# A change to a kernel

A Trainium2 kernel in raw Bass. Each change is traced through the code before it is run; then its result is given, and at the end why.

## The inputs

From the reference program:

~~~python
kernel_name = 'mk_vit_tower_d1_tok_img2048_r4_9c4b92'
~~~

The reference program's inputs, by name, type and shape:

~~~text
x: float32 [16, 192, 64, 2]
L0_tok_log_dt: float32 [192]
L0_tok_B_ri: float32 [192, 64, 2]
L0_tok_inv_A_real: float32 [192, 64]
L0_tok_A_imag: float32 [192, 64]
L0_attn_qk_w: float32 [512, 512]
L0_attn_vg_w: float32 [1024, 512]
L0_attn_o_w: float32 [512, 512]
L0_attn_a_w: float32 [16, 512]
L0_attn_b_w: float32 [16, 512]
L0_attn_b_bias: float32 [16]
L0_attn_beta_bias: float32 [16]
L0_attn_A_log: float32 [16]
L0_attn_dt_bias: float32 [16]
L0_attn_q_conv_w: float32 [256, 1, 4]
L0_attn_k_conv_w: float32 [256, 1, 4]
L0_attn_v_conv_w: float32 [512, 1, 4]
L0_ffn_gate_up_packed: int32 [2816, 64]
L0_ffn_gate_up_scales: float16 [4, 2816]
L0_ffn_down_packed: int32 [512, 176]
L0_ffn_down_scales: float16 [11, 512]
~~~

## The kernel

This version passes the check below. Parts that the changes do not touch are left out, as marked.

~~~python
import math
from contextlib import ExitStack
import concourse.bass as bass
from concourse import mybir
F32 = mybir.dt.float32
F16 = mybir.dt.float16
I32 = mybir.dt.int32
ALU = mybir.AluOpType
ACT = mybir.ActivationFunctionType
X = mybir.AxisListType.X
P = 128
B = 16
T = 192
C = 512
N = 64
H = 16
DK = 16
DV = 32
TC = 16
NCH = T // TC
TOK = TC * B
TT = P // B
NT = TOK // P
KC = C // P
TAPS = 4
HIST = (TAPS - 1) * B
QKV = 2 * H * DK + H * DV
NM = QKV // P
ROW = 2 * DK + DV + 2
FF = 1408
KF = FF // P
G = 128
NA, NB1, NB0 = KC, 8, 16
NJ = NA + NB1 + NB0
TWO_PI_INV = float(1.0 / (2.0 * math.pi))
ROUND = 1.5 * 2.0 ** 23
C1 = 6.28125
C2 = float(2.0 * math.pi - C1)
PI_SAFE = 3.1415925
EPS_LN = 1e-5
LN2_HIGH = 0.693359375
LN2_LOW = math.log(2.0) - LN2_HIGH
SETUP_ANGLES = 15 + 3 * 23
EPS_L2 = 1e-6
EPS_O = float(2.0 ** -23)
EPS_Y = 1e-6
NQK = 2 * H * DK
SIGN_EEM = -0x72000000
DOWN_PIECES = ((0, 5), (5, 10), (10, KF))
B_STEPS = 42
C_STEPS = 20
R_STEPS = 3 + 10 * TC
CODE_SCALE = 2.0 ** 14
def program(nc, ins, out):
    ctx = ExitStack()
    def sb(name, shape, dt=F32):
        return ctx.enter_context(nc.sbuf_tensor(name, shape, dt))
    def sem(name):
        return ctx.enter_context(nc.semaphore(name))
    with ctx:
# ... lines 61 to 71 left out
        wgu = sb("wgu", [P, KC, 2 * FF])
        wdn = sb("wdn", [P, KF, C])
        taps = sb("taps", [P, NM, TAPS])
        brow = sb("brow", [P, 4, H])
        state = sb("state", [P, 2, 2, DV * DK])
        cb = sb("cb", [P, NM, HIST + TOK])
        bstat = sb("bstat", [P, 32])
        cstat = sb("cstat", [P, 32])
        ab = sb("ab", [P, 3, NT, 2 * H])
        ob = sb("ob", [P, 3, NT, H])
        ps = ctx.enter_context(nc.psum_tensor("ps", [P, 8, 512], F32))
        words = 21300
        arena = sb("arena", [P, words])
        def carve(start=0):
            at = [start]
            def take(*shape):
                size = math.prod(shape)
                a = arena[:, at[0]:at[0] + size]
                at[0] += size
                assert at[0] <= words, at[0]
                if len(shape) == 2:
                    a = a.rearrange("p (a b) -> p a b", b=shape[1])
                if len(shape) == 3:
                    a = a.rearrange("p (a b c) -> p a b c", b=shape[1], c=shape[2])
                return a
            take.at = at
            return take
        take = carve()
        cc = take(14, T)
# ... lines 101 to 114 left out
        take = carve()
        cv = take(NM, TOK)
        pk = take(NT, H, ROW)
        xn = take(NT, C)
        sq = xn
        gt = take(NT, C)
        take = carve(max(ab_end, take.at[0]))
        x1, x2 = take(TC, B), take(TC, B)
        htok = take(NT, C)
        xT = take(KC, TOK)
        hT = xT.rearrange("p k (t c) -> p k t c", c=B)
        rp = take(2, TC, ROW)
        ro = take(2, TC, DV)
        prod, prodq = (take(2 * DV * DK).rearrange("p (g v d) -> p g v d", g=2, d=DK) for _ in range(2))
        mem, delta, nbd = take(2, DV), take(2, DV), take(2, TC)
        on, oT = take(NT, C), take(KC, TOK)
        x2n, x2T = on, oT
        res = take(NT, C)
        sg = take(2, TOK)
        hid = take(KF, TOK)
        gtc = hid[:, 0:4, :].rearrange("p (j a) n -> p j (a n)", j=NT)
        const_in, packed_in, dve_setup, act_setup, decoded, ready = (sem(n) for n in "const_in packed_in dve_setup act_setup decoded ready".split())
        x_in, a_dve, a_ang, a_trig, a_ops, a_h, a_hT, a_tok, a_htok = (sem("a_" + n) for n in "x dve ang trig ops h hT tok htok".split())
        b_dve, b_stats, b_rstd, b_scale, b_xn, b_xTp, b_xT = (sem("b_" + n) for n in "dve stats rstd scale xn xTp xT".split())
        b_qkv, b_cb, b_conv, b_silu, b_g, b_gt, b_ab = (sem("b_" + n) for n in "qkv cb conv silu g gt ab".split())
        b_z, b_e, b_one, b_ln, b_dec, b_exp, b_tr, b_pk, b_ss, b_rn, b_rows = (sem("b_" + n) for n in "z e one ln dec exp tr pk ss rn rows".split())
        b_pkout, b_hout, b_gout = sem("b_pkout"), sem("b_hout"), sem("b_gout")
        r_in, r_dve, r_pool, r_out = (sem("r_" + n) for n in "in dve pool out".split())
        c_oin, c_hin, c_gin, c_sq, c_dve, c_ms, c_rn, c_yo, c_on, c_oTp, c_oT = (sem("c_" + n) for n in "oin hin gin sq dve ms rn yo on oTp oT".split())
        c_att, c_stats, c_rstd, c_scale, c_x2, c_x2p, c_x2T = (sem("c_" + n) for n in "att stats rstd scale x2 x2p x2T".split())
        c_gu, c_sg, c_hid, c_down, c_sy, c_var, c_ry, c_res, c_out = (sem("c_" + n) for n in "gu sg hid down sy var ry res out".split())
        pkd = nc.dram_tensor("pk_scratch", (T, B * H, ROW), F32, kind="Internal").ap()
        od = nc.dram_tensor("o_scratch", (T, B * H, DV), F32, kind="Internal").ap()
        hd = nc.dram_tensor("h_scratch", (T * B, C), F32, kind="Internal").ap()
        gd = nc.dram_tensor("g_scratch", (T * B, C), F32, kind="Internal").ap()
        block = ctx.enter_context(nc.Block())
        N_CONST = 8 + 1 + 4 + 7 + 4
        def chunks(eng, body):
            for i in range(3):
                body(i, i if i < NCH else None, i - 1 if i >= 1 else None, i - 2 if i >= 2 else None)
            with eng.Fori(3, NCH) as i:
                body(i, i, i - 1, i - 2)
            for i in (NCH, NCH + 1):
                body(i, None, i - 1 if i == NCH else None, i - 2)
        @block.sync
        def _(sp):
# ... lines 161 to 165 left out
            def spread(dst, src, n):
                sp.dma_start(dst, src.rearrange("(o n) -> o n", o=1).to_broadcast([P, n])).then_inc(const_in, 16)
# ... lines 168 to 175 left out
            def load_codes(at, width, words, scale_row):
                sp.dma_start(packed[:, at:at + width], words.unsqueeze(1).to_broadcast([16, 8, width])).then_inc(packed_in, 16)
                sp.dma_start(scales[:, at:at + width], scale_row.to_broadcast([P, width])).then_inc(packed_in, 16)
# ... lines 179 to 187 left out
            def body(i, ab_, r, c):
                def tile_rows(x, j):
                    return bass.ds(x * TOK + j * P, P)
                if ab_ is not None:
                    sp.wait_ge(a_ops, 3 * ab_)
                    for half in (slice(0, N), slice(N, P)):
                        sp.dma_start(x1[half], ins["xr"][:, bass.ds(ab_ * TC, TC), :]).then_inc(x_in, 16)
                        sp.dma_start(x2[half], ins["xi"][:, bass.ds(ab_ * TC, TC), :]).then_inc(x_in, 16)
                if c is not None:
                    sp.wait_ge(r_pool, 5 * TC * c + 5 * TC)
                    for g in range(2):
                        sp.dma_start(od[bass.ds(c * TC, TC), g * P:g * P + P, :].rearrange("t q v -> q t v"), ro[:, g]).then_inc(r_out, 16)
                if r is not None:
                    sp.wait_ge(b_pkout, 16 * NT * r + 16 * NT)
                    for g in range(2):
                        sp.dma_start(rp[:, g], pkd[bass.ds(r * TC, TC), g * P:g * P + P, :].rearrange("t q x -> q t x")).then_inc(r_in, 16)
                if c is not None:
                    sp.wait_ge(c_out, 16 * TC * c)
                    for j in range(NT):
                        sp.wait_ge(b_hout, 16 * NT * c + 16 * NT)
                        sp.dma_start(res[:, j, :], hd[tile_rows(c, j), :]).then_inc(c_hin, 16)
                    for j in range(NT):
                        sp.wait_ge(b_gout, 16 * NT * c + 16 * NT)
                        sp.dma_start(gtc[:, j, :], gd[tile_rows(c, j), :]).then_inc(c_gin, 16)
                    sp.wait_ge(r_out, 32 * c + 32)
                    for j in range(NT):
                        sp.dma_start(on[:, j, :], od[bass.ds(c * TC + j * TT, TT)].rearrange("t (b h) v -> (t b) (h v)", b=B)).then_inc(c_oin, 16)
                if ab_ is not None:
                    for j in range(NT):
                        sp.wait_ge(a_htok, NT * ab_ + j + 1)
                        sp.dma_start(hd[tile_rows(ab_, j), :], htok[:, j, :]).then_inc(b_hout, 16)
                    for j in range(NT):
                        sp.wait_ge(b_gt, NT * ab_ + j + 1)
                        sp.dma_start(gd[tile_rows(ab_, j), :], gt[:, j, :]).then_inc(b_gout, 16)
                def rows_out():
                    for j in range(NT):
                        sp.wait_ge(b_rows, NT * ab_ + j + 1)
                        sp.dma_start(pkd[bass.ds(ab_ * TC + j * TT, TT)].rearrange("t (b h) x -> (t b) (h x)", b=B),
                                     pk[:, j].rearrange("p h x -> p (h x)")).then_inc(b_pkout, 16)
                if ab_ is not None:
                    rows_out()
                if c is not None:
                    for j in range(NT):
                        sp.wait_ge(c_res, NT * c + j + 1)
                        for t in range(TT):
                            sp.dma_start(out[:, bass.ds(c * TC + (j * TT + t), 1), :].rearrange("b t l -> (b t) l"),
                                         res[t * B:t * B + B, j, :]).then_inc(c_out, 16)
            chunks(sp, body)
# ... lines 236 to 238 left out
            sp.wait_ge(b_pkout, 16 * NT * NCH)
            sp.wait_ge(r_out, 32 * NCH)
        @block.vector
        def _(dve):
            n = [0]
            def step(i):
                n[0] += 1
                i.then_inc(dve_setup, 1)
                dve.wait_ge(dve_setup, n[0])
# ... lines 248 to 250 left out
            def exact_exp(dst, src, k, r, bits):
                step(dve.tensor_scalar(k, src, 1.0 / math.log(2.0), 126.0, ALU.mult, ALU.min))
                step(dve.tensor_scalar(k, k, -126.0, ROUND, ALU.max, ALU.add))
                step(dve.tensor_scalar(k, k, -ROUND, None, ALU.add))
# ... lines 255 to 280 left out
            step(dve.tensor_scalar(c_, t2, 0.5, math.pi / 2, ALU.mult, ALU.add))
            step(dve.tensor_scalar(c_, c_, PI_SAFE, None, ALU.min))
            assert n[0] == SETUP_ANGLES
            step(dve.tensor_scalar(t1, rho[:], -18.0, 1.0 / 32, ALU.max, ALU.mult))
# ... lines 285 to 323 left out
            def decode(width, dst, landed):
                dve.wait_ge(packed_in, landed)
                step(dve.tensor_scalar(codes[:, 0:width], packed[:, 0:width], shift[:, 0:1], 3, ALU.logical_shift_left, ALU.arith_shift_right))
                step(dve.tensor_scalar(codes[:, 0:width], codes[:, 0:width], SIGN_EEM, None, ALU.bitwise_and))
                dve.scalar_tensor_tensor(dst, values[:, 1:2 * width:2], CODE_SCALE, scales[:, 0:width], ALU.mult, ALU.mult).then_inc(decoded, 1)
# ... lines 329 to 337 left out
            def body(i, ab_, r, c):
                count = {}
                def chain(s, x, per):
                    count[s] = [0, per]
                    def step(i):
                        count[s][0] += 1
                        i.then_inc(s, 1)
                        dve.wait_ge(s, x * per + count[s][0])
                    return step
                def newton(step, y, v, tmp):
                    step(dve.tensor_tensor(tmp, y, y, ALU.mult))
                    step(dve.tensor_tensor(tmp, tmp, v, ALU.mult))
                    step(dve.tensor_scalar(tmp, tmp, -0.5, 1.5, ALU.mult, ALU.add))
                    step(dve.tensor_tensor(y, y, tmp, ALU.mult))
                def stats(step, stat, src, made):
                    for j in range(NT):
                        step(dve.bn_stats(stat[:, 6 * j:6 * j + 6], src[:, j, :]))
                    for j in range(NT):
                        dve.memset(stat[:, 31:32], 0.0)
                        step(dve.bn_aggr(stat[:, 12 + 2 * j:14 + 2 * j], stat[:, 6 * j:6 * j + 6]))
                    dve.tensor_scalar(stat[:, 16:18], stat[:, 13:16:2], EPS_LN, None, ALU.add).then_inc(made, 1)
                def scales_of(step, stat, rstd, x, made):
                    dve.wait_ge(rstd, 2 * x + 2)
                    newton(step, stat[:, 18:20], stat[:, 16:18], stat[:, 20:22])
                    dve.scalar_tensor_tensor(stat[:, 22:24], stat[:, 12:15:2], -1.0, stat[:, 18:20], ALU.mult, ALU.mult).then_inc(made, 1)
# ... lines 363 to 366 left out
                def over_j(a):
                    return a[:, tcs].unsqueeze(2).to_broadcast([P, TC, NJ])
                def over_t(a):
                    return a.unsqueeze(1).to_broadcast([P, TC, NJ])
                def over_a(a):
                    return a[:, tcs].unsqueeze(2).to_broadcast([P, TC, NA])
                def a_angles():
                    dve.wait_ge(b_pkout, 16 * NT * ab_)
                    dve.wait_ge(b_gout, 16 * NT * ab_)
                    dve.wait_ge(b_tr, NT * ab_)
                    a_step(dve.tensor_tensor(ang, over_j(theta), over_t(jvec[:]), ALU.mult))
                    a_step(dve.tensor_tensor(mag, over_j(rho), over_t(jvec[:]), ALU.mult))
                    for v in range(2):
                        tv = tab[:, v]
                        a_step(dve.scalar_tensor_tensor(whole, ang, TWO_PI_INV, over_t(turn[:, v, :]), ALU.mult, ALU.add))
                        a_step(dve.tensor_scalar(whole, whole, ROUND, -ROUND, ALU.add, ALU.add))
                        a_step(dve.scalar_tensor_tensor(tv, whole, -C1, ang, ALU.mult, ALU.add))
                        a_step(dve.scalar_tensor_tensor(tv, whole, -C2, tv, ALU.mult, ALU.add))
                        a_step(dve.tensor_tensor(tv, tv, over_t(offs[:, v, :]), ALU.add))
                        i = dve.tensor_scalar(tv, tv, PI_SAFE, -PI_SAFE, ALU.min, ALU.max)
                        a_step(i) if v == 0 else i.then_inc(a_ang, 1)
                def a_left():
                    dve.wait_ge(a_trig, 2 * ab_ + 2)
                    for v in range(2):
                        a_step(dve.tensor_tensor(tab[:, v], tab[:, v], mag, ALU.mult))
                    ea, eb = tab[:, 0, :, 0:NA], tab[:, 1, :, 0:NA]
                    a_step(dve.tensor_tensor(f[:, 0], over_a(u1), ea, ALU.mult))
                    a_step(dve.tensor_tensor(f[:, 2], over_a(u2), eb, ALU.mult))
                    a_step(dve.tensor_tensor(f[:, 0], f[:, 0], f[:, 2], ALU.add))
                    a_step(dve.tensor_tensor(f[:, 1], over_a(u2), ea, ALU.mult))
                    a_step(dve.tensor_tensor(f[:, 2], over_a(u1), eb, ALU.mult))
                    a_step(dve.tensor_tensor(f[:, 1], f[:, 1], f[:, 2], ALU.subtract))
                    dve.wait_ge(x_in, 64 * ab_ + 64)
                    full = [P, TC, NA, B]
                    a_step(dve.tensor_tensor(lft, x1.unsqueeze(2).to_broadcast(full), f[:, 0].unsqueeze(3).to_broadcast(full), ALU.mult))
                    a_step(dve.tensor_tensor(lft2, x2.unsqueeze(2).to_broadcast(full), f[:, 1].unsqueeze(3).to_broadcast(full), ALU.mult))
                    dve.tensor_tensor(lft, lft, lft2, ALU.add).then_inc(a_ops, 1)
                def a_right(half):
                    ts = slice(half * (TC // 2), half * (TC // 2) + TC // 2)
                    full = [P, TC // 2, NB1, NB0]
                    pl = [tab[:, v, ts, NA:NA + NB1].unsqueeze(3).to_broadcast(full) for v in range(2)]
                    ql = [tab[:, v, ts, NA + NB1:NJ].unsqueeze(2).to_broadcast(full) for v in range(2)]
                    dve.wait_ge(a_ops, 3 * ab_ + half + 1)
                    a_step(dve.tensor_tensor(rgt[:, ts], pl[0], ql[0], ALU.mult))
                    a_step(dve.tensor_tensor(rgt2, pl[1], ql[1], ALU.mult))
                    dve.tensor_tensor(rgt[:, ts], rgt[:, ts], rgt2, ALU.add).then_inc(a_ops, 1)
                def b_norm():
                    dve.wait_ge(a_htok, NT * ab_ + NT)
                    stats(b_step, bstat, htok, b_stats)
                def b_norm_end():
                    scales_of(b_step, bstat, b_rstd, ab_, b_scale)
                def b_convolve(ms):
                    for m in ms:
                        dve.wait_ge(b_cb, 2 * NM * ab_ + 2 * m + 2)
                        for q in range(1, TAPS):
                            i = dve.scalar_tensor_tensor(cv[:, m, :], cb[:, m, q * B:q * B + TOK], taps[:, m, q:q + 1], cv[:, m, :], ALU.mult, ALU.add)
                            b_step(i) if q < TAPS - 1 else i.then_inc(b_conv, 1)
                    if ms[-1] == NM - 1:
                        b_step(dve.tensor_copy(cb[:, :, 0:HIST], cb[:, :, TOK:TOK + HIST]))
                z, w, e = ab[:, 0], ab[:, 1], ab[:, 2]
                za, zb = z[:, :, 0:H], z[:, :, H:2 * H]
                def b_gates():
                    dve.wait_ge(b_ab, ab_ + 1)
                    bias = brow[:, 0:2, :].rearrange("p a h -> p (a h)").unsqueeze(1).to_broadcast([P, NT, 2 * H])
                    b_step(dve.tensor_tensor(z, ps[:, 2, 0:NT * 2 * H].rearrange("p (j x) -> p j x", j=NT), bias, ALU.add))
                    b_step(dve.scalar_tensor_tensor(w[:, :, 0:H], za, -1.0, za, ALU.mult, ALU.min))
                    dve.tensor_scalar(w[:, :, H:2 * H], zb, -1.0, None, ALU.mult).then_inc(b_z, 1)
                def b_gates_mid():
                    dve.wait_ge(b_e, ab_ + 1)
                    b_step(dve.tensor_scalar(e, e, 1.0, None, ALU.add))
                    dve.reciprocal(w[:, :, H:2 * H], e[:, :, H:2 * H]).then_inc(b_one, 1)
                def b_gates_end():
                    dve.wait_ge(b_ln, ab_ + 1)
                    b_step(dve.scalar_tensor_tensor(za, za, 0.0, w[:, :, 0:H], ALU.max, ALU.add))
                    dve.tensor_tensor(za, za, brow[:, 3, :].unsqueeze(1).to_broadcast([P, NT, H]), ALU.mult).then_inc(b_dec, 1)
                def b_lengths():
                    dve.wait_ge(b_pk, 4 * NT * ab_ + 4 * NT)
                    for j in range(NT):
                        b_step(dve.tensor_reduce(e[:, j, :], sq[:, j, :].rearrange("p (h d) -> p h d", d=DK), X, ALU.add))
                    dve.tensor_scalar(e, e, EPS_L2, None, ALU.add).then_inc(b_ss, 1)
                def b_rows_end():
                    dve.wait_ge(b_rn, 2 * ab_ + 2)
                    y = sq[:, 0, 0:NT * 2 * H].rearrange("p (j x) -> p j x", j=NT)
                    ytmp = sq[:, 1, 0:NT * 2 * H].rearrange("p (j x) -> p j x", j=NT)
                    newton(b_step, y, e, ytmp)
                    yq = y.rearrange("p j (h a) -> p j h a", a=2)
                    b_step(dve.tensor_scalar(yq[:, :, :, 0], yq[:, :, :, 0], float(DK) ** -0.5, None, ALU.mult))
                    for j in range(NT):
                        for a in range(2):
                            b_step(dve.tensor_tensor(pk[:, j, :, a * DK:a * DK + DK], pk[:, j, :, a * DK:a * DK + DK],
                                                     yq[:, j, :, a].unsqueeze(2).to_broadcast([P, H, DK]), ALU.mult))
                        b_step(dve.tensor_scalar(pk[:, j, :, 64], w[:, j, H:2 * H], 2.0, None, ALU.mult))
                        dve.wait_ge(b_exp, ab_ + 1)
                        dve.tensor_copy(pk[:, j, :, 65], za[:, j, :]).then_inc(b_rows, 1)
                if c is not None:
                    c_step = chain(c_dve, c, C_STEPS)
                ms, yo, otmp = ob[:, 0], ob[:, 1], ob[:, 2]
                def c_lengths():
                    for j in range(NT):
                        dve.wait_ge(c_sq, NT * c + j + 1)
                        c_step(dve.tensor_reduce(ms[:, j, :], sgsq(j).rearrange("p (h v) -> p h v", v=DV), X, ALU.add))
                    dve.tensor_scalar(ms, ms, 1.0 / DV, EPS_O, ALU.mult, ALU.add).then_inc(c_ms, 1)
                def c_scaled():
                    dve.wait_ge(c_rn, 2 * c + 2)
                    newton(c_step, yo, ms, otmp)
                    for j in range(NT):
                        o3 = on[:, j, :].rearrange("p (h v) -> p h v", v=DV)
                        dve.tensor_tensor(o3, o3, yo[:, j, :].unsqueeze(2).to_broadcast([P, H, DV]), ALU.mult).then_inc(c_yo, 1)
                def c_residual():
                    dve.wait_ge(c_hin, 16 * NT * c + 16 * NT)
                    for j in range(NT):
                        dve.wait_ge(c_att, NT * c + j + 1)
                        c_step(dve.tensor_tensor(res[:, j, :], res[:, j, :], ps[:, 5 + j, :], ALU.add))
                    stats(c_step, cstat, res, c_stats)
                def c_norm_end():
                    scales_of(c_step, cstat, c_rstd, c, c_scale)
                def c_hidden(ms_):
                    for m in ms_:
                        dve.wait_ge(c_sg, KF * c + m + 1)
                        dve.tensor_tensor(hid[:, m, :], sg[:, m % 2, :], ps[:, 3 + m % 4, TOK:2 * TOK], ALU.mult).then_inc(c_hid, 1)
                def c_result():
                    ys = cstat[:, 24:26]
                    dve.wait_ge(c_sy, NT * c + NT)
                    dve.tensor_scalar(ys, ys, 1.0 / C, EPS_Y, ALU.mult, ALU.add).then_inc(c_var, 1)
                    dve.wait_ge(c_ry, 2 * c + 2)
                    newton(c_step, cstat[:, 26:28], ys, cstat[:, 28:30])
                    for j in range(NT):
                        dve.scalar_tensor_tensor(res[:, j, :], ps[:, (7, 3)[j], :], cstat[:, 26 + j:27 + j], res[:, j, :],
                                                 ALU.mult, ALU.add).then_inc(c_res, 1)
                if r is not None:
                    at = R_STEPS * r + 3
                    beta, dec = rp[:, :, :, 64], rp[:, :, :, 65]
                    vb = rp[:, :, :, 2 * DK:2 * DK + DV]
                def r_start():
                    dve.wait_ge(r_in, 32 * r + 32)
                    dve.scalar_tensor_tensor(nbd, beta, -1.0, dec, ALU.mult, ALU.mult).then_inc(r_dve, 1)
                    for g in range(2):
                        dve.tensor_tensor(vb[:, g], vb[:, g], beta[:, g].unsqueeze(2).to_broadcast([P, TC, DV]), ALU.mult).then_inc(r_dve, 1)
                def r_token(t):
                    old, new = state[:, t % 2], state[:, (t + 1) % 2]
                    full = [P, DV, DK]
                    k = 10 * t
                    kt = [rp[:, g, t, DK:2 * DK].unsqueeze(1).to_broadcast(full) for g in range(2)]
                    for g in range(2):
                        dve.wait_ge(r_dve, at + k - 1 + g)
                        dve.tensor_tensor(prod[:, g], old[:, g].rearrange("p (v d) -> p v d", d=DK), kt[g], ALU.mult).then_inc(r_dve, 1)
                    for g in range(2):
                        dve.wait_ge(r_dve, at + k + 1 + g)
                        dve.tensor_reduce(mem[:, g], prod[:, g], X, ALU.add).then_inc(r_dve, 1)
                    for g in range(2):
                        dve.wait_ge(r_dve, at + k + 3 + g)
                        dve.scalar_tensor_tensor(delta[:, g], mem[:, g], nbd[:, g, t:t + 1], vb[:, g, t], ALU.mult, ALU.add).then_inc(r_dve, 1)
                    for g in range(2):
                        dve.wait_ge(r_dve, at + k + 5 + g)
                        dve.tensor_tensor(prod[:, g], delta[:, g].unsqueeze(2).to_broadcast(full), kt[g], ALU.mult).then_inc(r_dve, 1)
                    if t >= 2:
                        dve.wait_ge(r_pool, 5 * TC * r + 5 * t - 9)
                    else:
                        dve.wait_ge(r_pool, 5 * TC * r)
                    for g in range(2):
                        dve.wait_ge(r_dve, at + k + 7 + g)
                        dve.scalar_tensor_tensor(new[:, g], old[:, g], dec[:, g, t:t + 1], prod[:, g].rearrange("p v d -> p (v d)"), ALU.mult, ALU.add).then_inc(r_dve, 1)
                def sgsq(j):
                    return hid[:, 4 + 2 * j:6 + 2 * j, :].rearrange("p a n -> p (a n)")
                if ab_ is not None:
                    a_angles()
                if r is not None:
                    r_start()
                for t in range(TC):
                    if r is not None:
                        r_token(t)
                    if ab_ is not None and t >= 8 and t < 12:
                        b_convolve(range(2 * (t - 8), 2 * (t - 8) + 2))
                    if c is not None:
                        if t == 0:
                            c_lengths()
                        if t == 1:
                            c_scaled()
                        if t == 4:
                            c_residual()
                        if t == 5:
                            c_norm_end()
                        if t >= 7 and t < 13:
                            c_hidden(range(2 * (t - 7), min(2 * (t - 7) + 2, KF)))
                    if ab_ is not None:
                        if t == 1:
                            a_left()
                        if t in (2, 3):
                            a_right(t - 2)
                        if t == 5:
                            b_norm()
                        if t == 6:
                            b_norm_end()
                        if t == 12:
                            b_gates()
                        if t == 13:
                            b_gates_mid()
                        if t == 14:
                            b_gates_end()
                            b_lengths()
                        if t == 15:
                            b_rows_end()
                if c is not None:
                    c_result()
                for s, (k, per) in count.items():
                    assert k == per, (s, k, per)
            chunks(dve, body)
        @block.gpsimd
        def _(pool):
            def body(i, ab_, r, c):
                full = [P, 2, DV, DK]
                for t in range(TC):
                    if r is not None:
                        at = 5 * TC * r + 5 * t
                        if t == 0:
                            pool.wait_ge(r_out, 32 * r)
                        pool.wait_ge(r_dve, R_STEPS * r + 3 + 10 * (t + 1))
                        pool.wait_ge(r_pool, at)
                        new4 = state[:, (t + 1) % 2].rearrange("p g (v d) -> p g v d", d=DK)
                        pool.tensor_tensor(prodq, new4, rp[:, :, t, 0:DK].unsqueeze(2).to_broadcast(full), ALU.mult).then_inc(r_pool, 1)
                        for q, width in enumerate((8, 4, 2, 1)):
                            pool.wait_ge(r_pool, at + q + 1)
                            dst = prodq[:, :, :, 0:width] if width > 1 else ro[:, :, t].unsqueeze(3)
                            pool.tensor_tensor(dst, prodq[:, :, :, 0:width], prodq[:, :, :, width:2 * width], ALU.add).then_inc(r_pool, 1)
                    if c is not None and t == 2:
                        pool.wait_ge(c_gin, 16 * NT * c + 16 * NT)
                        for j in range(NT):
                            pool.wait_ge(c_yo, NT * c + j + 1)
                            pool.tensor_tensor(on[:, j, :], on[:, j, :], gtc[:, j, :], ALU.mult).then_inc(c_on, 1)
            chunks(pool, body)
        @block.scalar
        def _(act):
            act.wait_ge(const_in, 16 * N_CONST)
            act.wait_ge(dve_setup, SETUP_ANGLES)
            act.activation(cc[:, 5, :], cc[:, 5, :], ACT.Sin).then_inc(act_setup, 1)
            act.activation(cc[:, 6, :], cc[:, 6, :], ACT.Sin).then_inc(act_setup, 1)
            act.wait_ge(ready, 1)
            def body(i, ab_, r, c):
                def rsqrt(dst, src, ready_, x, made):
                    act.wait_ge(ready_, x + 1)
                    act.activation(dst, src, ACT.Ln).then_inc(made, 1)
                    act.wait_ge(made, 2 * x + 1)
                    act.activation(dst, dst, ACT.Exp, scale=-0.5).then_inc(made, 1)
                def evacuate(dst, bank, filled, x, done, count=NT):
                    for j in range(count):
                        act.wait_ge(filled, count * x + j + 1)
                        act.activation(dst[:, :, j * P:j * P + P], ps[:, bank + j, :].rearrange("p (k n) -> p k n", n=P), ACT.Copy).then_inc(done, 1)
                def normalized(dst, src, stat, scaled, x, done):
                    act.wait_ge(scaled, x + 1)
                    for j in range(NT):
                        act.activation(dst[:, j, :], src[:, j, :], ACT.Identity, scale=stat[:, 18 + j:19 + j], bias=stat[:, 22 + j:23 + j]).then_inc(done, 1)
                def convolution_in(ms):
                    for m in ms:
                        act.wait_ge(b_qkv, NM * ab_ + m + 1)
                        act.activation(cb[:, m, HIST:HIST + TOK], ps[:, m % 3, 0:TOK], ACT.Copy).then_inc(b_cb, 1)
                        act.wait_ge(b_cb, 2 * NM * ab_ + 2 * m + 1)
                        act.activation(cv[:, m, :], cb[:, m, 0:TOK], ACT.Copy, scale=taps[:, m, 0:1]).then_inc(b_cb, 1)
                def convolution_out(ms):
                    for m in ms:
                        act.wait_ge(b_conv, NM * ab_ + m + 1)
                        act.activation(cv[:, m, :], cv[:, m, :], ACT.Silu).then_inc(b_silu, 1)
                def gate(ms):
                    for m in ms:
                        act.wait_ge(c_gu, KF * c + m + 1)
                        act.wait_ge(c_hid, KF * c + max(m - 1, 0))
                        act.activation(sg[:, m % 2, :], ps[:, 3 + m % 4, 0:TOK], ACT.Silu).then_inc(c_sg, 1)
                if ab_ is not None:
                    act.wait_ge(a_ang, ab_ + 1)
                    act.activation(mag, mag, ACT.Exp).then_inc(a_trig, 1)
                    act.activation(tab, tab, ACT.Sin).then_inc(a_trig, 1)
                if c is not None:
                    for j in range(NT):
                        act.wait_ge(c_oin, 16 * NT * c + 16 * NT)
                        act.wait_ge(c_down, NT * c)
                        act.activation(hid[:, 4 + 2 * j:6 + 2 * j, :].rearrange("p a n -> p (a n)"), on[:, j, :], ACT.Square).then_inc(c_sq, 1)
                    rsqrt(ob[:, 1], ob[:, 0], c_ms, c, c_rn)
                    evacuate(oT, 3, c_oTp, c, c_oT)
                if ab_ is not None:
                    for j in range(NT):
                        act.wait_ge(a_h, NT * ab_ + j + 1)
                        src = ps[:, j, :].rearrange("p (t a c) -> p t a c", a=NA, c=B)
                        act.activation(hT[:, :, j * TT:j * TT + TT, :].rearrange("p a t c -> p t a c"), src, ACT.Copy).then_inc(a_hT, 1)
                    for j in range(NT):
                        act.wait_ge(a_tok, NT * ab_ + j + 1)
                        act.wait_ge(b_hout, 16 * NT * ab_)
                        act.activation(htok[:, j, :], ps[:, j, :], ACT.Copy).then_inc(a_htok, 1)
                if c is not None:
                    rsqrt(cstat[:, 18:20], cstat[:, 16:18], c_stats, c, c_rstd)
                if ab_ is not None:
                    rsqrt(bstat[:, 18:20], bstat[:, 16:18], b_stats, ab_, b_rstd)
                if c is not None:
                    normalized(x2n, res, cstat, c_scale, c, c_x2)
                    evacuate(x2T, 3, c_x2p, c, c_x2T)
                if ab_ is not None:
                    normalized(xn, htok, bstat, b_scale, ab_, b_xn)
                    evacuate(xT, 0, b_xTp, ab_, b_xT)
                for q in range(4):
                    if c is not None:
                        gate(range(2 * q, 2 * q + 2))
                    if ab_ is not None:
                        convolution_in(range(2 * q, 2 * q + 2))
                        if q > 0:
                            convolution_out(range(2 * q - 2, 2 * q))
                if c is not None:
                    gate(range(8, KF))
                if ab_ is not None:
                    convolution_out(range(6, 8))
                    for j in range(NT):
                        act.wait_ge(b_g, NT * ab_ + j + 1)
                        act.activation(gt[:, j, :], ps[:, j, :], ACT.Silu).then_inc(b_gt, 1)
                    act.wait_ge(b_z, ab_ + 1)
                    act.activation(ab[:, 2], ab[:, 1], ACT.Exp).then_inc(b_e, 1)
                    act.wait_ge(b_one, ab_ + 1)
                    act.activation(ab[:, 1, :, 0:H], ab[:, 2, :, 0:H], ACT.Ln).then_inc(b_ln, 1)
                    act.wait_ge(b_dec, ab_ + 1)
                    act.activation(ab[:, 0, :, 0:H], ab[:, 0, :, 0:H], ACT.Exp).then_inc(b_exp, 1)
                    for j in range(NT):
                        act.wait_ge(b_tr, NT * ab_ + j + 1)
                        qk = ps[:, 0, :].rearrange("p (a h d) -> p a h d", a=2, d=DK)
                        at = 4 * NT * ab_ + 4 * j
                        act.activation(pk[:, j, :, 0:DK], qk[:, 0], ACT.Copy).then_inc(b_pk, 1)
                        act.activation(pk[:, j, :, DK:2 * DK], qk[:, 1], ACT.Copy).then_inc(b_pk, 1)
                        act.activation(pk[:, j, :, 2 * DK:2 * DK + DV], ps[:, 1, :].rearrange("p (h v) -> p h v", v=DV), ACT.Copy).then_inc(b_pk, 1)
                        act.wait_ge(b_pk, at + 2)
                        act.activation(sq[:, j, :].rearrange("p (h d) -> p h d", h=H), pk[:, j, :, 0:2 * DK], ACT.Square).then_inc(b_pk, 1)
                    y = sq[:, 0, 0:NT * 2 * H].rearrange("p (j x) -> p j x", j=NT)
                    rsqrt(y, ab[:, 2], b_ss, ab_, b_rn)
                if c is not None:
                    for j in range(NT):
                        act.wait_ge(c_down, NT * c + j + 1)
                        act.activation(on[:, j, :], ps[:, (7, 3)[j], :], ACT.Square, accum_out=cstat[:, 24 + j:25 + j]).then_inc(c_sy, 1)
                    rsqrt(cstat[:, 26:28], cstat[:, 24:26], c_var, c, c_ry)
            chunks(act, body)
        @block.tensor
        def _(pe):
            pe.wait_ge(const_in, 16 * N_CONST)
            pe.wait_ge(ready, 1)
            def transposed(bank, src, pieces, done):
                for k in range(pieces):
                    mm = pe.transpose(ps[:, bank, k * P:k * P + P], src(k), ident[:])
                if done is not None:
                    mm.then_inc(done, 1)
            def product(dst, left, right, pieces, done):
                for k in range(pieces):
                    mm = pe.matmul(dst, left(k), right(k), start=(k == 0), stop=(k == pieces - 1))
                if done is not None:
                    mm.then_inc(done, 1)
            def body(i, ab_, r, c):
                def a_mixer():
# ... lines 716 to 718 left out
                    for t in range(TC):
                        mm = pe.matmul(ps[:, t // TT, (t % TT) * 64:(t % TT) * 64 + 64],
                                       rgt[:, t].rearrange("p a b -> p (a b)"),
                                       lft[:, t].rearrange("p a b -> p (a b)"), start=True, stop=True)
                        if t % TT == TT - 1:
                            mm.then_inc(a_h, 1)
                    pe.wait_ge(a_hT, NT * ab_ + NT)
                    for j in range(NT):
                        transposed(j, lambda k: hT[:, k, j * TT:j * TT + TT, :].rearrange("p t c -> p (t c)"), KC, a_tok)
                def b_turn():
                    pe.wait_ge(a_htok, NT * ab_ + NT)
                    for j in range(NT):
                        pe.wait_ge(b_xn, NT * ab_ + j + 1)
                        transposed(j, lambda k: xn[:, j, k * P:k * P + P], KC, b_xTp)
                    pe.wait_ge(b_xT, NT * ab_ + NT)
                def b_qkv_of(ms):
                    for m in ms:
                        if m >= 3:
                            pe.wait_ge(b_cb, 2 * NM * ab_ + 2 * m - 5)
                        product(ps[:, m % 3, 0:TOK], lambda k: wqkv[:, k, m * P:m * P + P], lambda k: xT[:, k, :], KC, b_qkv)
                def b_gates():
                    pe.wait_ge(b_cb, 2 * NM * ab_ + 2 * NM)
                    for j in range(NT):
                        for k in range(KC):
                            mm = pe.matmul(ps[:, 2, j * 2 * H:(j + 1) * 2 * H], xT[:, k, j * P:j * P + P], wab[:, k, :], start=(k == 0), stop=(k == KC - 1))
                    mm.then_inc(b_ab, 1)
                    for j in range(NT):
                        product(ps[:, j, :], lambda k: xT[:, k, j * P:j * P + P], lambda k: wg[:, k, :], KC, b_g)
                def b_rows_of():
                    pe.wait_ge(b_silu, NM * ab_ + NM)
                    pe.wait_ge(b_gt, NT * ab_ + NT)
                    for j in range(NT):
                        pe.wait_ge(b_pk, 4 * NT * ab_ + 4 * j)
                        transposed(0, lambda k: cv[:, k, j * P:j * P + P], 4, None)
                        transposed(1, lambda k: cv[:, 4 + k, j * P:j * P + P], 4, b_tr)
                def c_attention():
                    for j in range(NT):
                        pe.wait_ge(c_on, NT * c + j + 1)
                        pe.wait_ge(c_res, NT * c)
                        transposed(3 + j, lambda k: on[:, j, k * P:k * P + P], KC, c_oTp)
                    pe.wait_ge(c_oT, NT * c + NT)
                    for j in range(NT):
                        product(ps[:, 5 + j, :], lambda k: oT[:, k, j * P:j * P + P], lambda k: wo[:, k, :], KC, c_att)
                def c_turn():
                    for j in range(NT):
                        pe.wait_ge(c_x2, NT * c + j + 1)
                        transposed(3 + j, lambda k: x2n[:, j, k * P:k * P + P], KC, c_x2p)
                    pe.wait_ge(c_x2T, NT * c + NT)
                def c_gate_up(ms):
                    for m in ms:
                        if m >= 4:
                            pe.wait_ge(c_hid, KF * c + m - 3)
                        bank = 3 + m % 4
                        product(ps[:, bank, 0:TOK], lambda k: wgu[:, k, m * P:m * P + P], lambda k: x2T[:, k, :], KC, None)
                        product(ps[:, bank, TOK:2 * TOK], lambda k: wgu[:, k, FF + m * P:FF + m * P + P], lambda k: x2T[:, k, :], KC, c_gu)
                def c_down_of():
                    pe.wait_ge(c_hid, KF * c + KF)
                    for j in range(NT):
                        product(ps[:, (7, 3)[j], :], lambda k: hid[:, k, j * P:j * P + P], lambda k: wdn[:, k, :], KF, c_down)
                if c is not None:
                    c_attention()
                if ab_ is not None:
                    a_mixer()
                if c is not None:
                    c_turn()
                    c_gate_up(range(0, 2))
                if ab_ is not None:
                    b_turn()
                    b_qkv_of(range(0, 3))
                if c is not None:
                    c_gate_up(range(2, 4))
                if ab_ is not None:
                    b_qkv_of(range(3, 7))
                if c is not None:
                    c_gate_up(range(4, 6))
                if ab_ is not None:
                    b_qkv_of(range(7, NM))
                if c is not None:
                    c_gate_up(range(6, KF))
                if ab_ is not None:
                    b_gates()
                if c is not None:
                    c_down_of()
                if ab_ is not None:
                    b_rows_of()
            chunks(pe, body)
_OUT = (B, T, C)
def kernel(**inputs):
    import numpy as np
    import concourse.bacc as bacc
    from concourse.bass_utils import run_bass_kernel_spmd as run
    nc = bacc.Bacc("TRN2", target_bir_lowering=False, num_devices=1)
    x = np.asarray(inputs["x"])
    g = {k[3:]: np.asarray(v) for k, v in inputs.items() if k.startswith("L0_")}
    host = {
        "xr": x[..., 0].transpose(2, 1, 0), "xi": x[..., 1].transpose(2, 1, 0),
        "aim": g["tok_A_imag"].T, "ainv": g["tok_inv_A_real"].T,
        "br": g["tok_B_ri"][..., 0].T, "bi": g["tok_B_ri"][..., 1].T, "log_dt": g["tok_log_dt"],
        "wqkv": np.concatenate([g["attn_qk_w"], g["attn_vg_w"][:C]]).T, "wg": g["attn_vg_w"][C:].T,
        "wab": np.concatenate([g["attn_a_w"], g["attn_b_w"]]).T, "wo": g["attn_o_w"].T,
        "taps": np.concatenate([g["attn_q_conv_w"], g["attn_k_conv_w"], g["attn_v_conv_w"]]).reshape(NM, P, TAPS).transpose(1, 0, 2),
        "dt_bias": g["attn_dt_bias"], "b_bias": g["attn_b_bias"], "beta_bias": g["attn_beta_bias"], "A_log": g["attn_A_log"],
        "gup": g["ffn_gate_up_packed"].T, "gus": g["ffn_gate_up_scales"],
        "dnp": g["ffn_down_packed"].T, "dns": g["ffn_down_scales"],
    }
    j = np.concatenate([P * np.arange(NA), NB0 * np.arange(NB1), np.arange(NB0)]).astype(np.float32)
    turn = np.zeros((P, 2, NJ), np.float32)
    turn[:, 0, :NA + NB1] = 0.25
    turn[:N, 0, NA + NB1:] = 0.25
    turn[:N, 1, NA + NB1:] = 0.5
    turn[N:, 1, NA + NB1:] = 0.25
    sgn = np.zeros((P, 4), np.float32)
    sgn[:N, 0] = 1.0
    sgn[N:, 1] = 1.0
    host.update(k_ident=np.eye(P, dtype=np.float32), k_jvec=np.tile(j, (P, 1)), k_turn=turn,
                k_offs=(turn * np.float32(2 * np.pi)).astype(np.float32), k_sgn=sgn,
                k_shift=(28 - 4 * (np.arange(P) % 8)).astype(np.int32).reshape(P, 1))
    host = {k: np.ascontiguousarray(v) for k, v in host.items()}
    aps = {k: nc.dram_tensor("in_" + k, v.shape, mybir.dt.from_np(v.dtype), kind="ExternalInput").ap() for k, v in host.items()}
    o = nc.dram_tensor("out_0", _OUT, F32, kind="ExternalOutput").ap()
    program(nc, aps, o)
    r = run(nc, [{"in_" + k: v for k, v in host.items()}], core_ids=[0])
    return r.results[0]["out_0"]
~~~

## The check

Each version is built for the chip and then run in the instruction-level simulator with its race detector on. The run must end, and the outputs must be finite and agree with the reference within bounds. A version can fail by a data race, a semaphore race, a deadlock, NaN or inf, wrong values, a read of memory that it has not written, or a refusal by the build. The simulator fills memory that was never written with NaN and refuses most reads of bytes that still belong to an earlier tile. The race detector takes semaphore waits and drains, with what follows from them, as order. Queue order serves between TensorE's matmuls and transposes, except in the row-tile case below; on another engine it does not order a compute instruction's write after an earlier compute instruction's read, whatever the distance. It also counts as data races, when nothing orders them, two engines on one PSUM bank and 32-partition quadrant, reads included; two matmuls from different row tiles of one tiling mode into one bank and quadrant; and two Pool instructions in which different Q7 cores both read or both write the same 16 partitions, the cores being counted from each operand's start partition. A wait on an engine's compute instruction covers its earlier compute instructions. Most reads of SBUF or PSUM bytes last written under another tensor's name are refused, padding included.

## Change 1, to the kernel above

~~~diff
--- before.py
+++ after.py
@@ -129,6 +129,7 @@
         mem, delta, nbd = take(2, DV), take(2, DV), take(2, TC)
         on, oT = take(NT, C), take(KC, TOK)
         x2n, x2T = on, oT
+        squares = oT.rearrange("p k n -> p (k n)").rearrange("p (j n) -> p j n", j=NT)
         res = take(NT, C)
         sg = take(2, TOK)
         hid = take(KF, TOK)
@@ -202,6 +203,10 @@
                     for g in range(2):
                         sp.dma_start(rp[:, g], pkd[bass.ds(r * TC, TC), g * P:g * P + P, :].rearrange("t q x -> q t x")).then_inc(r_in, 16)
                 if c is not None:
+                    sp.wait_ge(c_sy, NT * c)
+                    sp.wait_ge(r_out, 32 * c + 32)
+                    for j in range(NT):
+                        sp.dma_start(on[:, j, :], od[bass.ds(c * TC + j * TT, TT)].rearrange("t (b h) v -> (t b) (h v)", b=B)).then_inc(c_oin, 16)
                     sp.wait_ge(c_out, 16 * TC * c)
                     for j in range(NT):
                         sp.wait_ge(b_hout, 16 * NT * c + 16 * NT)
@@ -209,9 +214,6 @@
                     for j in range(NT):
                         sp.wait_ge(b_gout, 16 * NT * c + 16 * NT)
                         sp.dma_start(gtc[:, j, :], gd[tile_rows(c, j), :]).then_inc(c_gin, 16)
-                    sp.wait_ge(r_out, 32 * c + 32)
-                    for j in range(NT):
-                        sp.dma_start(on[:, j, :], od[bass.ds(c * TC + j * TT, TT)].rearrange("t (b h) v -> (t b) (h v)", b=B)).then_inc(c_oin, 16)
                 if ab_ is not None:
                     for j in range(NT):
                         sp.wait_ge(a_htok, NT * ab_ + j + 1)
@@ -464,7 +466,7 @@
                 def c_lengths():
                     for j in range(NT):
                         dve.wait_ge(c_sq, NT * c + j + 1)
-                        c_step(dve.tensor_reduce(ms[:, j, :], sgsq(j).rearrange("p (h v) -> p h v", v=DV), X, ALU.add))
+                        c_step(dve.tensor_reduce(ms[:, j, :], squares[:, j, :].rearrange("p (h v) -> p h v", v=DV), X, ALU.add))
                     dve.tensor_scalar(ms, ms, 1.0 / DV, EPS_O, ALU.mult, ALU.add).then_inc(c_ms, 1)
                 def c_scaled():
                     dve.wait_ge(c_rn, 2 * c + 2)
@@ -526,45 +528,44 @@
                     for g in range(2):
                         dve.wait_ge(r_dve, at + k + 7 + g)
                         dve.scalar_tensor_tensor(new[:, g], old[:, g], dec[:, g, t:t + 1], prod[:, g].rearrange("p v d -> p (v d)"), ALU.mult, ALU.add).then_inc(r_dve, 1)
-                def sgsq(j):
-                    return hid[:, 4 + 2 * j:6 + 2 * j, :].rearrange("p a n -> p (a n)")
                 if ab_ is not None:
                     a_angles()
+                    a_left()
+                if c is not None:
+                    c_lengths()
+                if ab_ is not None:
+                    a_right(0)
+                if c is not None:
+                    c_scaled()
+                if ab_ is not None:
+                    a_right(1)
                 if r is not None:
                     r_start()
                 for t in range(TC):
                     if r is not None:
                         r_token(t)
-                    if ab_ is not None and t >= 8 and t < 12:
-                        b_convolve(range(2 * (t - 8), 2 * (t - 8) + 2))
+                    if ab_ is not None and t in range(7, 11):
+                        b_convolve(range(2 * (t - 7), 2 * (t - 7) + 2))
                     if c is not None:
-                        if t == 0:
-                            c_lengths()
                         if t == 1:
-                            c_scaled()
-                        if t == 4:
                             c_residual()
-                        if t == 5:
+                        if t == 2:
                             c_norm_end()
-                        if t >= 7 and t < 13:
-                            c_hidden(range(2 * (t - 7), min(2 * (t - 7) + 2, KF)))
+                        if t in range(5, 11):
+                            c_hidden(range(2 * (t - 5), min(2 * (t - 5) + 2, KF)))
                     if ab_ is not None:
-                        if t == 1:
-                            a_left()
-                        if t in (2, 3):
-                            a_right(t - 2)
-                        if t == 5:
+                        if t == 2:
                             b_norm()
-                        if t == 6:
+                        if t == 3:
                             b_norm_end()
+                        if t == 11:
+                            b_gates()
                         if t == 12:
-                            b_gates()
+                            b_gates_mid()
                         if t == 13:
-                            b_gates_mid()
-                        if t == 14:
                             b_gates_end()
                             b_lengths()
-                        if t == 15:
+                        if t == 14:
                             b_rows_end()
                 if c is not None:
                     c_result()
@@ -575,6 +576,11 @@
         def _(pool):
             def body(i, ab_, r, c):
                 full = [P, 2, DV, DK]
+                if c is not None:
+                    pool.wait_ge(c_gin, 16 * NT * c + 16 * NT)
+                    for j in range(NT):
+                        pool.wait_ge(c_yo, NT * c + j + 1)
+                        pool.tensor_tensor(on[:, j, :], on[:, j, :], gtc[:, j, :], ALU.mult).then_inc(c_on, 1)
                 for t in range(TC):
                     if r is not None:
                         at = 5 * TC * r + 5 * t
@@ -588,11 +594,6 @@
                             pool.wait_ge(r_pool, at + q + 1)
                             dst = prodq[:, :, :, 0:width] if width > 1 else ro[:, :, t].unsqueeze(3)
                             pool.tensor_tensor(dst, prodq[:, :, :, 0:width], prodq[:, :, :, width:2 * width], ALU.add).then_inc(r_pool, 1)
-                    if c is not None and t == 2:
-                        pool.wait_ge(c_gin, 16 * NT * c + 16 * NT)
-                        for j in range(NT):
-                            pool.wait_ge(c_yo, NT * c + j + 1)
-                            pool.tensor_tensor(on[:, j, :], on[:, j, :], gtc[:, j, :], ALU.mult).then_inc(c_on, 1)
             chunks(pool, body)
         @block.scalar
         def _(act):
@@ -637,8 +638,7 @@
                 if c is not None:
                     for j in range(NT):
                         act.wait_ge(c_oin, 16 * NT * c + 16 * NT)
-                        act.wait_ge(c_down, NT * c)
-                        act.activation(hid[:, 4 + 2 * j:6 + 2 * j, :].rearrange("p a n -> p (a n)"), on[:, j, :], ACT.Square).then_inc(c_sq, 1)
+                        act.activation(squares[:, j, :], on[:, j, :], ACT.Square).then_inc(c_sq, 1)
                     rsqrt(ob[:, 1], ob[:, 0], c_ms, c, c_rn)
                     evacuate(oT, 3, c_oTp, c, c_oT)
                 if ab_ is not None:
@@ -652,12 +652,10 @@
                         act.activation(htok[:, j, :], ps[:, j, :], ACT.Copy).then_inc(a_htok, 1)
                 if c is not None:
                     rsqrt(cstat[:, 18:20], cstat[:, 16:18], c_stats, c, c_rstd)
-                if ab_ is not None:
-                    rsqrt(bstat[:, 18:20], bstat[:, 16:18], b_stats, ab_, b_rstd)
-                if c is not None:
                     normalized(x2n, res, cstat, c_scale, c, c_x2)
                     evacuate(x2T, 3, c_x2p, c, c_x2T)
                 if ab_ is not None:
+                    rsqrt(bstat[:, 18:20], bstat[:, 16:18], b_stats, ab_, b_rstd)
                     normalized(xn, htok, bstat, b_scale, ab_, b_xn)
                     evacuate(xT, 0, b_xTp, ab_, b_xT)
                 for q in range(4):
@@ -667,13 +665,14 @@
                         convolution_in(range(2 * q, 2 * q + 2))
                         if q > 0:
                             convolution_out(range(2 * q - 2, 2 * q))
-                if c is not None:
-                    gate(range(8, KF))
                 if ab_ is not None:
                     convolution_out(range(6, 8))
                     for j in range(NT):
                         act.wait_ge(b_g, NT * ab_ + j + 1)
                         act.activation(gt[:, j, :], ps[:, j, :], ACT.Silu).then_inc(b_gt, 1)
+                if c is not None:
+                    gate(range(8, KF))
+                if ab_ is not None:
                     act.wait_ge(b_z, ab_ + 1)
                     act.activation(ab[:, 2], ab[:, 1], ACT.Exp).then_inc(b_e, 1)
                     act.wait_ge(b_one, ab_ + 1)
@@ -788,19 +787,21 @@
                 if c is not None:
                     c_gate_up(range(2, 4))
                 if ab_ is not None:
-                    b_qkv_of(range(3, 7))
+                    b_qkv_of(range(3, 6))
                 if c is not None:
                     c_gate_up(range(4, 6))
                 if ab_ is not None:
-                    b_qkv_of(range(7, NM))
-                if c is not None:
-                    c_gate_up(range(6, KF))
+                    b_qkv_of(range(6, NM))
+                if c is not None:
+                    c_gate_up(range(6, 8))
                 if ab_ is not None:
                     b_gates()
                 if c is not None:
+                    c_gate_up(range(8, KF))
+                if ab_ is not None:
+                    b_rows_of()
+                if c is not None:
                     c_down_of()
-                if ab_ is not None:
-                    b_rows_of()
             chunks(pe, body)
 _OUT = (B, T, C)
 def kernel(**inputs):
~~~

### Trace

1. The hunks, in the diff's order.
 - Names: `squares` is a new view of `oT` (SBUF, shared with `x2T`).
 - sync: the `on` loads (`c_oin`) move ahead of the `c_out` wait and the `res` and `gtc` loads, and gain `sp.wait_ge(c_sy, NT * c)`.
 - vector, `c_lengths`: reads `squares` instead of `hid[:, 4:8]`.
 - vector, schedule: `a_left`, `c_lengths`, `a_right(0)`, `c_scaled`, `a_right(1)` go before `r_start`. `b_convolve` runs at t=7..10, `c_hidden` at t=5..10, the norms at t=1..3, the gates and rows at t=11..14.
 - gpsimd: the gating of `on` by `gtc` moves from t=2 to the start of the body.
 - scalar: squares go to `squares` and the `c_down` wait goes. The `b_stats` rsqrt moves behind the x2T evacuation. `gate(range(8, KF))` moves behind `convolution_out(range(6, 8))` and the `gt` activations.
 - tensor: qkv is split 3..5 and 6..7, gate-up is split 6..7 and 8..10, and `b_rows_of` precedes `c_down_of`.

2. `squares`: does the shape fit, and who owned the bytes? `oT` holds KC*TOK = 4*256 = 1024 words, and `squares` is 2 by 512 = 1024. ACT writes it from `on` before the DVE read, which `c_sq` NT*c+j+1 orders. The earlier readers are PE's gate-up matmuls through `x2T` of chunk c-1. ACT waited for `c_gu` up to KF*c in `gate(range(8, KF))` of the previous body, so those are done. The later write is `evacuate(oT, 3, c_oTp, ...)`, behind c_oTp, behind `c_on`, behind `c_yo`, which DVE raises after its reductions were each waited for by `c_step`. No unordered pair there.

3. The removed wait `act.wait_ge(c_down, NT * c)`: it guarded the write into `hid[:, 4:8]` against PE's down product. ACT no longer writes `hid` there. `gtc` in `hid[:, 0:4]` is loaded after `c_out` 16*TC*c, which follows `c_res`, `c_sy` and both `c_down` increments. Nothing is lost with the removed wait.

4. The `on` loads: can they overwrite bytes in use? The last users in chunk c-1 are the PE transposes of `x2n` and ACT's final Square into `on`, which raises `c_sy`. ACT's Square itself follows `c_down`, so PE has finished with `x2n`. For c=0 the wait is for 0; for c=1 it is for 2, both Squares. The source `od` is guarded by `r_out` 32*c+32. That access is ordered.

5. Pool: is the early gating able to block? It needs `c_gin` and `c_yo`. SP reaches the `gtc` loads after waits met by the previous body. DVE reaches `c_scaled` before any `r_token`, so no Pool token result is needed first. PE's `c_attention` then gets `c_on`. Pool's token 0 follows, and DVE's `r_token(2)` waits for `r_pool` 5*TC*r+1, which Pool supplies. This opening does not deadlock.

6. DVE head against ACT for i=2 (ab_=2, r=1, c=0). DVE: `a_angles`, then `a_left` waits for `a_trig` 6, met by ACT's first two activations. `c_lengths` waits for `c_sq` 1 and 2. `a_right(0)` waits for `a_ops` 7, raised by `a_left`. `c_scaled` waits for `c_rn` 2. ACT gives `a_trig`, `c_sq` and `c_rn` before `evacuate(oT, ...)`. `a_mixer`'s opening lines are left out, so its waits are not examined; all three `a_ops` increments are produced by DVE by then.

7. Norms: `c_residual` at t=1 needs `c_att`, `c_norm_end` at t=2 needs `c_rstd`, `b_norm_end` at t=3 needs `b_rstd`. ACT's order is hT, htok, `c_rstd`, x2n, x2T, `b_rstd`. PE's `c_turn` follows `a_mixer`, and `b_norm` needs `a_htok`, which ACT gave earlier. The order closes.

8. Middle part, both chunks active; counts below are within the chunk. ACT q=0: gate 0,1 and conv_in 0,1. DVE t=5: `c_hidden` 0,1; t=6: 2,3. ACT q=1: gate 2,3 (gate 3 needs `c_hid` 2), conv_in 2,3, then `convolution_out` 0,1 needs `b_conv` 2. DVE t=7 gives b_convolve 0,1, then `c_hidden` 4,5. PE qkv 3..5 needs `b_cb` 1, 3, 5, available from conv_in 0..2, and gate-up 4,5 needs `c_hid` 1 and 2. ACT q=2: gate 4,5 (needs `c_hid` 3, 4), conv_in 4,5, conv_out 2,3. DVE t=8 gives b_convolve 2,3, then `c_hidden` 6,7. PE qkv 6,7 needs `b_cb` 7 and 9, from conv_in 3 and 4; gate-up 6,7 needs `c_hid` 3, 4. ACT q=3: gate 6,7 (needs `c_hid` 5, 6), conv_in 6,7, conv_out 4,5. DVE t=9 gives b_convolve 4,5. All meet.

9. What follows on each engine from there?
 - DVE at t=9, after b_convolve 4,5, runs `c_hidden(range(2 * (t - 5), ...))` = 8,9. For m=8 it executes `dve.wait_ge(c_sg, KF * c + m + 1)`, that is c_sg >= 9 for c=0. `b_convolve` for 6,7 comes only at t=10.
 - ACT after q=3 runs `convolution_out(range(6, 8))`. For m=6 it executes `act.wait_ge(b_conv, NM * ab_ + m + 1)`, that is b_conv >= 8*2+7 = 23. `gate(range(8, KF))`, the only source of the ninth `c_sg`, now comes after it and after the `gt` activations.
 
 Values at that point: `c_sg` is 8, from gates 0..7. `b_conv` is 16+6 = 22, since each m raises it once and only 0..5 are convolved. DVE waits for ACT's gate 8; ACT waits for DVE's convolution 6. Neither semaphore has another incrementer in the printed code, so the cycle cannot open.

10. Could another order avoid it? Each engine's waits stand in its own program stream, so later instructions do not pass them. Before the change the same places met: `b_convolve(6,7)` and `c_hidden(8,9)` both fell at t=11 with the convolution first, and ACT ran gate 8 before `convolution_out(6, 8)`. The change reversed both. Bodies i=0 and i=1 have `c` None and pass this place; i=2 is the first with both chunks.

11. Remaining places. PE's gate-up 8 needs `c_hid` 5, and banks 3..6 keep their guards. `b_rows_of` uses banks 0,1 behind `b_gt` and `b_pk`, while `c_down_of` uses 7 and 3 behind `c_hid` KF*c+11. Banks stay disjoint between the swapped parts. Step counts stay the same: each helper is still called as many times per body, so the `count` assertion holds. `c_hidden` covers 0..10 over t=5..10 and `b_convolve` 0..7 over t=7..10.

12. Earlier races in bodies 0 and 1: `a_left` for ab_=1 writes the overlaid arena after `a_angles` waited for `b_pkout` 32, `b_gout` 32 and `b_tr` 2, and DVE's own uses were waited for. No unordered access appears before body 2. The forecast is a deadlock in body i=2, certain on every schedule: DVE held at c_sg >= 9, ACT held at b_conv >= 23, then PE, SP and Pool behind them.

Verdict before the run: it deadlocks (chance of passing: 2 in 100).

### Result

The version deadlocked.

~~~text
DeadlockException: Deadlock detected!
simulate(): machine quiescent with 19 timeline(s) still parked — deadlock:
  core 0 I-179: parked on SemWait { wait: SyncWait { sync_type: semaphore, id: 127, ant_name: Some("b_gt"), wait_mode: sem_ge_imm, wait_value: Some(5), wait_reg: None }, receive_overhead_ns: 0 }
  core 0 I-1964: parked on SemWait { wait: SyncWait { sync_type: semaphore, id: 166, ant_name: Some("c_sg"), wait_mode: sem_ge_imm, wait_value: Some(9), wait_reg: None }, receive_overhead_ns: 7 }
  core 0 I-4207: parked on SemWait { wait: SyncWait { sync_type: semaphore, id: 144, ant_name: Some("r_dve"), wait_mode: sem_ge_imm, wait_value: Some(276), wait_reg: None }, receive_overhead_ns: 8 }
  core 0 I-5177: parked on SemWait { wait: SyncWait { sync_type: semaphore, id: 124, ant_name: Some("b_conv"), wait_mode: sem_ge_imm, wait_value: Some(23), wait_reg: None }, receive_overhead_ns: 8 }
[cut]
~~~

## Trying a fix

Step 9 found it: DVE's `c_sg` 9 and ACT's `b_conv` 23 close the cycle, holding SP at `b_gt` 5 and Pool at `r_dve` 276; the message is cut after these. Convolving 6 and 7 before `c_hidden` 8 cures it and keeps ACT's new gate order.

~~~diff
--- before.py
+++ after.py
@@ -545,6 +545,6 @@
                     if r is not None:
                         r_token(t)
-                    if ab_ is not None and t in range(7, 11):
-                        b_convolve(range(2 * (t - 7), 2 * (t - 7) + 2))
+                    if ab_ is not None and t in range(6, 10):
+                        b_convolve(range(2 * (t - 6), 2 * (t - 6) + 2))
                     if c is not None:
                         if t == 1:
~~~

At t=9 the convolutions 6 and 7 need only `b_cb` from `convolution_in`, so `b_conv` reaches 24 before DVE waits for `c_sg` 9. ACT then passes SiLU and `gt` to gate 8. The earlier pairs fall as in the original, one token behind `c_hidden`'s start, and PE's `c_hid` guards are met. Step counts stay. The remaining risk is a later fault hidden by body 2's deadlock, or one in the left-out `a_mixer` waits; the printed orders close. Chance of passing: 89 in 100.

The patched version passed the check.

The patched version passed the check (it was not run on a chip), so moving the convolution pairs to t=6..9 opens the cycle, and no later fault was hidden behind body 2. The patch cures the fault and adds no wait. It moves each convolution pair one token earlier than the change had it; ACT's gate order stays. Moving `gate(range(8, KF))` back before `convolution_out(range(6, 8))` should serve too, untested. The pass does not show the left-out waits of `a_mixer`.

## Why change 1 failed

The deciding rule comes from the code: each wait holds the later instructions of its engine's stream, so two streams that each wait for what the other issues later never move. Before the change, each engine issued what the other needed ahead of its own wait: DVE the convolutions 6 and 7, ACT gate 8. A chip would hang too (not run); the Trainium skill's page "Debugging Trainium Hangs" names unsatisfiable waits as a cause.

The trace in hindsight. Step 9 decided it, and step 10 rightly names the old protection.

Step 5 is false in "after waits met by the previous body": ahead of the `gtc` loads stands the wait for `r_out` 32*c+32, whose last 32 come from two DMAs that this body issues. Only their `r_pool` condition comes from the previous body, so no block follows.

Step 6 left the opening of `a_mixer` unexamined, and step 12's claim of no earlier unordered access was only sampled. The patched version keeps the early `on` loads, `squares` and the removed `c_down` wait, and the check found no fault in them.

To carry over. When a change reorders interleaved pipelines on two or more engines, compare the orders item by item: for each wait, check that its producer's instruction does not stand behind a wait whose own producer, directly or through further engines, comes later on the first engine, starting with the first body in which both pipelines are active.
